# A change to a kernel

A Trainium2 kernel in Tile for eight cores. Each change is traced through the code before it is run; then its result is given, and at the end why.

## The inputs

From the reference program:

~~~python
kernel_name = 'mk_sandwich_d1_jaxref_r8_49f40a'
~~~

The reference program's inputs, by name, type and shape, before any split over the cores:

~~~text
L0_attn_x: bfloat16 [8, 512, 128]
L0_attn_w_qkv: bfloat16 [128, 6144]
L0_attn_w_out: bfloat16 [1024, 128]
L0_ffn_router_W: bfloat16 [128, 15]
L0_ffn_router_b: bfloat16 [15]
L0_ffn_sW1: bfloat16 [128, 128]
L0_ffn_sb1: bfloat16 [128]
L0_ffn_sW2: bfloat16 [128, 128]
L0_ffn_sb2: bfloat16 [128]
L0_ffn_eW1: bfloat16 [15, 128, 128]
L0_ffn_eb1: bfloat16 [15, 128]
L0_ffn_eW2: bfloat16 [15, 128, 128]
L0_ffn_eb2: bfloat16 [15, 128]
~~~

## The kernel

This version passes the check below.

~~~python
from contextlib import ExitStack
import concourse.bass as bass
import concourse.tile as tile
from concourse import mybir
from concourse.masks import make_identity
from concourse.kernels.custom_comms.mesh import tile_mesh_allgather_device
F32 = mybir.dt.float32
BF = mybir.dt.bfloat16
AF = mybir.ActivationFunctionType
ALU = mybir.AluOpType
AX = mybir.AxisListType
GROUPS = [list(range(8))]
ALL8 = ("core_a", "core_b", "hbm")
P = 128
NB = 4
H = 8
E = 15
SCALE = 128 ** -0.5
EPS = 1e-5
BIG = 1e30
def input_shard_spec():
    return {
        "L0_attn_x": (ALL8, None, None),
        "L0_attn_w_out": (ALL8, None),
    }
def kernel(tc, ins, outs):
    with ExitStack() as es:
        _body(tc, ins, outs, es)
def _body(tc, ins, outs, es):
    nc = tc.nc
    out = outs[0]
    x_in = ins["L0_attn_x"]
    wqkv = ins["L0_attn_w_qkv"]
    cst = es.enter_context(tc.tile_pool(name="cst", bufs=1))
    wk = es.enter_context(tc.tile_pool(name="wk", bufs=4))
    st = es.enter_context(tc.tile_pool(name="st", bufs=4))
    ps_s = es.enter_context(tc.tile_pool(name="ps_s", bufs=4, space=bass.MemoryType.PSUM))
    ps_e = es.enter_context(tc.tile_pool(name="ps_e", bufs=2, space=bass.MemoryType.PSUM))
    ps_c = es.enter_context(tc.tile_pool(name="ps_c", bufs=2, space=bass.MemoryType.PSUM))
    def mm_tile(shape, dt=F32, name="c"):
        return ps_c.tile(shape, dt, name=name, tag="c")
    def e_tile(shape, dt=F32, name="e"):
        return ps_e.tile(shape, dt, name=name, tag="e")
    def s_tile(shape, dt=F32, name="s"):
        return ps_s.tile(shape, dt, name=name, tag="s")
    x_sb = cst.tile([P, NB, 128], BF, name="x_sb")
    xv = x_in[0].rearrange("(b p) d -> p b d", p=P)
    nc.sync.dma_start(x_sb[:, 0:2, :], xv[:, 0:2, :])
    nc.scalar.dma_start(x_sb[:, 2:4, :], xv[:, 2:4, :])
    pid = nc.scalar.partition_id()
    wqu = cst.tile([P, 2, H * 128], BF, name="wqu")
    nc.sync.dma_start(wqu[:], wqkv[:, 0:2 * 1024].rearrange("k (t e) -> k t e", t=2))
    wown = cst.tile([P, 3, 128], BF, name="wown")
    nc.scalar.dma_start(
        wown[:],
        wqkv[:, 3072:6144].rearrange("k (t e) -> k t e", t=3)[:, :, bass.ds(pid * 128, 128)],
    )
    wvu = cst.tile([P, H * 128], BF, name="wvu")
    nc.sync.dma_start(wvu[:], wqkv[:, 2 * 1024:3 * 1024])
    wo = cst.tile([P, 128], BF, name="wo")
    nc.sync.dma_start(wo[:], ins["L0_attn_w_out"][:, :])
    b1r = cst.tile([E + 1, 128], BF, name="b1r")
    b2r = cst.tile([E + 1, 128], BF, name="b2r")
    rw = cst.tile([P, E], BF, name="rw")
    rb = cst.tile([1, E], BF, name="rb")
    w1 = cst.tile([P, E + 1, 128], BF, name="w1")
    w2 = cst.tile([P, E + 1, 128], BF, name="w2")
    ident = cst.tile([P, P], BF, name="ident")
    make_identity(nc, ident[:])
    nident = cst.tile([P, P], BF, name="nident")
    nc.gpsimd.tensor_scalar(nident[:], ident[:], -1.0, None, ALU.mult)
    ones = cst.tile([1, P], BF, name="ones")
    nc.vector.memset(ones[:], 1.0)
    mneg = cst.tile([P, NB, 128], BF, name="mneg")
    nc.gpsimd.memset(mneg[:], 0.0)
    nc.gpsimd.affine_select(mneg[:], mneg[:], pattern=[[0, NB], [-1, 128]], compare_op=ALU.is_gt, fill=-BIG, base=0, channel_multiplier=1)
    epst = cst.tile([P, 1], F32, name="epst")
    nc.vector.memset(epst[:], EPS)
    vo = cst.tile([P, NB, H, 130], BF, name="vo")
    nc.gpsimd.memset(vo[:, :, :, 128:130], 1.0)
    tl0 = nc.scalar.preload_act_table_set("natural_log_exp_and_others")
    def ln_scale(src, nb):
        stats = st.tile([P, nb, 6], F32, name="stats")
        mv = st.tile([P, nb, 2], F32, name="mv")
        for b in range(nb):
            nc.vector.bn_stats(stats[:, b, :], src(b))
        for b in range(nb):
            nc.vector.bn_aggr(mv[:, b, :], stats[:, b, :])
        lnv = st.tile([P, nb], F32, name="lnv")
        rstd = st.tile([P, nb], F32, name="rstd")
        nc.scalar.activation(lnv[:], mv[:, :, 1], AF.Ln, bias=epst[:])
        last = nc.scalar.activation(rstd[:], lnv[:], AF.Exp, scale=-0.5)
        return mv, rstd, last
    def ln_apply(dst, src, mv, rstd, nb):
        for b in range(nb):
            nc.vector.tensor_scalar(dst(b), src(b), mv[:, b, 0:1], rstd[:, b:b + 1], ALU.subtract, ALU.mult)
    wuT = cst.tile([P, 2, H * 128], BF, name="wuT")
    au = cst.tile([P, H * 128], BF, name="au")
    for g in range(2):
        gs = slice(g * 512, (g + 1) * 512)
        wuT_ps = s_tile([P, 2, 512], BF, "wuT_ps")
        for t in range(2):
            for k in range(4):
                nc.tensor.transpose(wuT_ps[:, t, k * 128:(k + 1) * 128], wqu[:, t, (g * 4 + k) * 128:(g * 4 + k + 1) * 128], ident[:])
        if g == 0:
            nc.vector.tensor_copy(wuT[:, :, gs], wuT_ps[:])
        else:
            nc.scalar.copy(wuT[:, :, gs], wuT_ps[:])
    xn = cst.tile([P, NB, 128], BF, name="xn")
    mv, rstd, last = ln_scale(lambda b: x_sb[:, b, :], NB)
    ln_apply(lambda b: xn[:, b, :], lambda b: x_sb[:, b, :], mv, rstd, NB)
    with tc.issue_after(last.ins):
        tl1 = nc.scalar.preload_act_table_set("silu_and_others")
    xnT_ps = mm_tile([P, 512], BF, "xnT_ps")
    for b in range(NB):
        nc.tensor.transpose(xnT_ps[:, b * 128:(b + 1) * 128], xn[:, b, :], ident[:])
    xnT = cst.tile([P, 512], BF, name="xnT")
    nc.vector.tensor_copy(xnT[:], xnT_ps[:])
    def make_au(g):
        gs = slice(g * 512, (g + 1) * 512)
        f = mm_tile([P, 512], F32, "f")
        for k in range(4):
            hs = slice((g * 4 + k) * 128, (g * 4 + k + 1) * 128)
            nc.tensor.matmul(f[:, k * 128:(k + 1) * 128], wuT[:, 0, hs], wuT[:, 1, hs], start=True, stop=True)
        with tc.issue_after(tl1.ins):
            nc.scalar.activation(au[:, gs], f[:], AF.Copy, scale=SCALE)
    make_au(0)
    wT_ps = mm_tile([P, 3, 128], BF, "wT_ps")
    for k in range(3):
        nc.tensor.transpose(wT_ps[:, k, :], wown[:, k, :], ident[:])
    wT = cst.tile([P, 3, 128], BF, name="wT")
    nc.vector.tensor_copy(wT[:], wT_ps[:])
    f_ps = mm_tile([P, 2, 128], F32, "f_ps")
    nc.tensor.matmul(f_ps[:, 0, :], wT[:, 0, :], wT[:, 1, :], start=True, stop=True)
    nc.tensor.matmul(f_ps[:, 1, :], wT[:, 2, :], wo[:], start=True, stop=True)
    mine = cst.tile([P, 2 * 128], BF, name="mine")
    nc.vector.tensor_scalar(mine[:, :128], f_ps[:, 0, :], SCALE, None, ALU.mult)
    nc.vector.tensor_copy(mine[:, 128:], f_ps[:, 1, :])
    every = cst.tile([P, H, 2 * 128], BF, name="every")
    tile_mesh_allgather_device(tc, every[:], mine[:], "R p f -> S p R f", replica_groups=GROUPS)
    make_au(1)
    def behind(t):
        nc.gpsimd.tensor_copy(t, every[0:1, 0, 0:1])
    behind(w1[0:1, 0, 0:1])
    behind(w2[0:1, 0, 0:1])
    behind(b1r[0:1, 0:1])
    nc.sync.dma_start(b1r[:E, :], ins["L0_ffn_eb1"][:, :])
    nc.sync.dma_start(b1r[E:E + 1, :], ins["L0_ffn_sb1"][None, :])
    nc.sync.dma_start(w1[:, :E, :], ins["L0_ffn_eW1"][:, :, :].rearrange("e d h -> d e h"))
    nc.sync.dma_start(w1[:, E, :], ins["L0_ffn_sW1"][:, :])
    nc.sync.dma_start(rw[:], ins["L0_ffn_router_W"][:, :])
    nc.sync.dma_start(rb[:], ins["L0_ffn_router_b"][None, :])
    nc.sync.dma_start(b2r[:E, :], ins["L0_ffn_eb2"][:, :])
    nc.sync.dma_start(b2r[E:E + 1, :], ins["L0_ffn_sb2"][None, :])
    nc.sync.dma_start(w2[:, :E, :], ins["L0_ffn_eW2"][:, :, :].rearrange("e d h -> d e h"))
    nc.sync.dma_start(w2[:, E, :], ins["L0_ffn_sW2"][:, :])
    vu = cst.tile([P, NB, H * 128], BF, name="vu")
    quT = cst.tile([P, H, 512], BF, name="quT")
    qT = cst.tile([P, H, 512], BF, name="qT")
    silT = cst.tile([P, H, 512], BF, name="silT")
    def copy_on(eng, dst, src):
        if eng == "act":
            with tc.issue_after(tl1.ins):
                nc.scalar.copy(dst, src)
        else:
            nc.vector.tensor_copy(dst, src)
    def proj(dst, w, h, eng, tile):
        m = tile([P, 512])
        nc.tensor.matmul(m[:], w, xnT[:], start=True, stop=True)
        copy_on(eng, dst[:, h, :], m[:])
    def qu_of(hp):
        for h in (2 * hp, 2 * hp + 1):
            proj(quT, au[:, h * 128:(h + 1) * 128], h, "dve", e_tile)
    def q_of(hp):
        for h in (2 * hp, 2 * hp + 1):
            proj(qT, every[:, h, 0:128], h, "dve", e_tile)
    def vu_of(hp, eng):
        hs = slice(hp * 256, hp * 256 + 256)
        for c in range(2):
            m = e_tile([P, 2, 256])
            for b in range(2):
                nc.tensor.matmul(m[:, b, :], xnT[:, (2 * c + b) * 128:(2 * c + b + 1) * 128], wvu[:, hs], start=True, stop=True)
            copy_on(eng, vu[:, 2 * c:2 * c + 2, hs], m[:])
    def v_of(b, eng):
        for g in range(2):
            m = mm_tile([P, 4, 128])
            nc.tensor.matmul(m[:], xnT[:, b * 128:(b + 1) * 128], every[:, g * 4:(g + 1) * 4, 128:256], start=True, stop=True)
            copy_on(eng, vo[:, b, g * 4:(g + 1) * 4, 0:128], m[:])
    def z_of(h):
        z = s_tile([P, 512])
        nc.tensor.matmul(z[:], ident[:], mneg[:], start=True, stop=False)
        for b in range(NB):
            sl = slice(b * 128, (b + 1) * 128)
            nc.tensor.matmul(z[:, sl], xnT[:, sl], quT[:, h, sl], start=False, stop=b == NB - 1)
        la = wk.tile([P, 512], BF, name="la")
        with tc.issue_after(tl1.ins):
            nc.scalar.activation(la[:], z[:], AF.Tanh, scale=0.5)
        la2 = wk.tile([P, 512], BF, name="la2")
        nc.vector.tensor_scalar(la2[:], la[:], 1.0, None, ALU.add)
        return la2
    def su_of(h, la3):
        su = s_tile([P, 512])
        for b in range(NB):
            sl = slice(b * 128, (b + 1) * 128)
            nc.tensor.matmul(su[:, sl], vu[:, b, h * 128:(h + 1) * 128], la3[:, sl], start=True, stop=True)
        sil = wk.tile([P, 512], BF, name="sil")
        with tc.issue_after(tl1.ins):
            last_silu = nc.scalar.activation(sil[:], su[:], AF.Silu, scale=0.5)
        nc.gpsimd.affine_select(silT[:, h, :], sil[:], pattern=[[0, NB], [1, 128]], compare_op=ALU.is_ge, fill=BIG, base=0, channel_multiplier=-1)
        return last_silu
    la = [None] * H
    qu_of(0)
    la[0] = z_of(0)
    vu_of(0, "act")
    la[1] = z_of(1)
    qu_of(1)
    for hp in range(4):
        h0 = 2 * hp
        if hp < 3:
            la[h0 + 2] = z_of(h0 + 2)
            vu_of(hp + 1, "act" if hp < 1 else "dve")
        su_of(h0, la[h0])
        if hp < 3:
            la[h0 + 3] = z_of(h0 + 3)
        if hp < 2:
            qu_of(hp + 2)
        last_silu = su_of(h0 + 1, la[h0 + 1])
    for hp in range(4):
        q_of(hp)
        v_of(hp, "act")
    with tc.issue_after(last_silu.ins):
        tl2 = nc.scalar.preload_act_table_set("natural_log_exp_and_others")
    es.enter_context(tc.issue_after(tl2.ins))
    def sil_sub(dst, h, b):
        nc.tensor.matmul(dst, nident[:], silT[:, h, b * 128:(b + 1) * 128], start=False, stop=True)
    NH = [4, 2, 1, 1]
    pT = [cst.tile([P, H // NH[i], i + 1, NH[i], 128], BF, name=f"pT{i}") for i in range(NB)]
    def scores(i):
        n = NH[i]
        for g in range(H // n):
            s = s_tile([P, i + 1, n, 128], name="s")
            hs = slice(g * n, g * n + n)
            for j in range(i + 1):
                nc.tensor.matmul(s[:, j, :, :], xnT[:, j * 128:(j + 1) * 128], qT[:, hs, i * 128:(i + 1) * 128], start=True, stop=j < i)
            nc.tensor.matmul(s[:, i, :, :], nident[:], silT[:, hs, i * 128:(i + 1) * 128], start=False, stop=True)
            nc.scalar.activation(pT[i][:, g, :, :, :], s[:], AF.Exp)
    HG = [[0, 1, 2], [3, 4, 5], [6, 7]]
    tmpP = cst.tile([P, H, NB, 128], BF, name="tmpP")
    rdall = cst.tile([P, NB, H], F32, name="rdall")
    def pv(i):
        for heads in HG:
            n = len(heads)
            o = e_tile([P, 3, 129])
            for k, h in enumerate(heads):
                for j in range(i + 1):
                    nc.tensor.matmul(o[:, k, :], pT[i][:, h // NH[i], j, h % NH[i], :], vo[:, j, h, 0:129], start=j == 0, stop=j == i)
            rd = rdall[:, i, heads[0]:heads[0] + n].unsqueeze(2)
            nc.vector.reciprocal(rd, o[:, :n, 128:129])
            nc.vector.tensor_tensor(tmpP[:, heads[0]:heads[0] + n, i, :], o[:, :n, 0:128], rd.to_broadcast([P, n, 128]), ALU.mult)
    x1 = cst.tile([P, NB, 128], F32, name="x1")
    fin = cst.tile([P, NB, 128], BF, name="fin")
    xtT = cst.tile([P, NB * 128], BF, name="xtT")
    cw = cst.tile([P, NB, E + 1], F32, name="cw")
    nc.gpsimd.memset(cw[:], 1.0)
    cwT = cst.tile([E + 1, NB * 128], BF, name="cwT")
    t3 = cst.tile([P, NB, 8], F32, name="t3")
    nc.gpsimd.memset(t3[:], 3.0e38)
    def residual_norm(src, base, dst, nb, eng):
        stats = st.tile([P, 2, 6], F32, name="stats_r")
        mv = st.tile([P, 2, 2], F32, name="mv_r")
        for b in range(nb):
            nc.vector.bn_stats(stats[:, b, :], src(b))
        for b in range(nb):
            nc.vector.bn_aggr(mv[:, b, :], stats[:, b, :])
        lnv = st.tile([P, 2], F32, name="lnv_r")
        rstd = st.tile([P, 2], F32, name="rstd_r")
        nc.scalar.activation(lnv[:, :nb], mv[:, :nb, 1], AF.Ln, bias=epst[:])
        nc.scalar.activation(rstd[:, :nb], lnv[:, :nb], AF.Exp, scale=-0.5)
        u = st.tile([P, 2, 128], F32, name="u")
        for b in range(nb):
            nc.vector.tensor_scalar(u[:, b, :], src(b), mv[:, b, 0:1], None, ALU.subtract)
        for b in range(nb):
            nc.vector.scalar_tensor_tensor(dst(b), u[:, b, :], rstd[:, b:b + 1], base(b), ALU.mult, ALU.add)
    def chain(b0, nb, eng):
        bank = mm_tile([P, 512], F32, "bank")
        acc = bank[:, 0:nb * 128]
        xtT_ps = bank[:, 256:256 + nb * 64].bitcast(BF)
        cwT_ps = bank[:E + 1, 384:384 + nb * 64].bitcast(BF)
        lg = bank[:, 0:nb * 16].rearrange("p (b e) -> p b e", b=nb)[:, :, 0:E]
        ts = slice(b0 * 128, (b0 + nb) * 128)
        for h in range(H):
            nc.tensor.matmul(acc, ident[:], tmpP[:, h, b0:b0 + nb, :].rearrange("p a b -> p (a b)"), start=h == 0, stop=h == H - 1)
        residual_norm(lambda b: acc[:, b * 128:(b + 1) * 128], lambda b: x_sb[:, b0 + b, :], lambda b: x1[:, b0 + b, :], nb, eng)
        xt = st.tile([P, 2, 128], BF, name="xt")
        mv, rstd, _ = ln_scale(lambda b: x1[:, b0 + b, :], nb)
        for b in range(nb):
            eng.tensor_scalar(xt[:, b, :], x1[:, b0 + b, :], mv[:, b, 0:1], rstd[:, b:b + 1], ALU.subtract, ALU.mult)
        for b in range(nb):
            nc.tensor.transpose(xtT_ps[:, b * 128:(b + 1) * 128], xt[:, b, :], ident[:])
        nc.scalar.copy(xtT[:, ts], xtT_ps)
        for b in range(nb):
            nc.tensor.matmul(lg[:, b, :], xtT[:, (b0 + b) * 128:(b0 + b + 1) * 128], rw[:], start=True, stop=False)
            nc.tensor.matmul(lg[:, b, :], ones[:], rb[:], start=False, stop=True)
        top = st.tile([P, 2, 8], F32, name="top")
        rest = st.tile([P, 2, E], F32, name="rest")
        nmx = st.tile([P, 2], F32, name="nmx")
        ex = st.tile([P, 2, E], F32, name="ex")
        den = st.tile([P, 2], F32, name="den")
        rd = st.tile([P, 2], F32, name="rd2")
        sel = st.tile([P, 2, E], F32, name="sel")
        for b in range(nb):
            nc.vector.max(top[:, b, :], lg[:, b, :])
        nc.vector.tensor_scalar(nmx[:, :nb], top[:, :nb, 0], -1.0, None, ALU.mult)
        for b in range(nb):
            nc.scalar.activation(ex[:, b, :], lg[:, b, :], AF.Exp, bias=nmx[:, b:b + 1], accum_out=den[:, b:b + 1])
        nc.gpsimd.tensor_copy(t3[:, b0:b0 + nb, 0:3], top[:, :nb, 0:3])
        for b in range(nb):
            nc.vector.match_replace(rest[:, b, :], t3[:, b0 + b, :], lg[:, b, :], 3.0e38)
        nc.vector.reciprocal(rd[:, :nb], den[:, :nb])
        nc.vector.scalar_tensor_tensor(sel[:, :nb, :], rest[:, :nb, :], 3.0e38, ex[:, :nb, :], ALU.is_ge, ALU.mult)
        nc.vector.tensor_tensor(cw[:, b0:b0 + nb, 0:E], sel[:, :nb, :], rd[:, :nb].unsqueeze(2).to_broadcast([P, nb, E]), ALU.mult)
        cwb = st.tile([P, 2, E + 1], BF, name="cwb")
        nc.gpsimd.tensor_copy(cwb[:, :nb, :], cw[:, b0:b0 + nb, :])
        for b in range(nb):
            nc.tensor.transpose(cwT_ps[:, b * 128:(b + 1) * 128], cwb[:, b, :], ident[:])
        nc.scalar.copy(cwT[:, ts], cwT_ps)
    half = cst.tile([E + 1, 1], F32, name="half")
    nc.gpsimd.memset(half[:], 1.0)
    nc.gpsimd.affine_select(half[:], half[:], pattern=[[0, 1]], compare_op=ALU.is_ge, fill=0.0, base=7, channel_multiplier=-1)
    nb1 = cst.tile([P, E + 1], F32, name="nb1")
    b1c = cst.tile([P, E + 1], F32, name="b1c")
    b2x = cst.tile([E + 1, 128], BF, name="b2x")
    def biases():
        t = mm_tile([P, E + 1], BF, "b1T_ps")
        nc.tensor.transpose(t[:], b1r[:], ident[:E + 1, :E + 1])
        b1T = cst.tile([P, E + 1], BF, name="b1T")
        nc.vector.tensor_copy(b1T[:], t[:])
        nc.vector.tensor_copy(b1c[:], t[:])
        nc.vector.tensor_scalar(nb1[:], t[:], -1.0, None, ALU.mult)
        w = mm_tile([P, E + 1], F32, "bw_ps")
        for e in range(E + 1):
            nc.tensor.matmul(w[:, e:e + 1], w2[:, e, :], b1T[:, e:e + 1], start=True, stop=True)
        bw = cst.tile([P, E + 1], BF, name="bw")
        nc.vector.tensor_copy(bw[:], w[:])
        t2 = mm_tile([E + 1, P], BF, "bwT_ps")
        nc.tensor.transpose(t2[:], bw[:], ident[:])
        nc.vector.scalar_tensor_tensor(b2x[:], t2[:], half[:], b2r[:], ALU.mult, ALU.add)
    hT = cst.tile([P, E + 1, NB * 128], BF, name="hT")
    hS = cst.tile([P, E + 1, 3 * 128], BF, name="hS")
    cwB = {nb: cst.tile([P, E + 1, nb * 128], BF, name=f"cwB{nb}") for nb in (1, 2)}
    cwD = {nb: nc.dram_tensor(f"cwD{nb}", [E + 1, nb * 128], BF) for nb in (1, 2)}
    def spread(b0, nb):
        nc.sync.dma_start(cwD[nb][:, :], cwT[:, b0 * 128:(b0 + nb) * 128])
        nc.sync.dma_start(cwB[nb][:].rearrange("p e t -> p (e t)"), cwD[nb][:, :].rearrange("e t -> (e t)").partition_broadcast(P))
    def scaled(b0, nb):
        ts = slice(b0 * 128, (b0 + nb) * 128)
        for e0 in range(0, E + 1, 4):
            nc.vector.tensor_tensor(hS[:, e0:e0 + 4, ts], hT[:, e0:e0 + 4, ts], cwB[nb][:, e0:e0 + 4, :], ALU.mult)
    def finish_scaled(b0, nb, eng):
        y = mm_tile([P, nb, 128], F32, "y")
        for b in range(nb):
            t = slice((b0 + b) * 128, (b0 + b + 1) * 128)
            nc.tensor.matmul(y[:, b, :], cwT[:, t], b2r[:], start=True, stop=False)
            for e in range(E + 1):
                nc.tensor.matmul(y[:, b, :], hS[:, e, t], w2[:, e, :], start=False, stop=e == E)
        residual_norm(lambda b: y[:, b, :], lambda b: x1[:, b0 + b, :], lambda b: fin[:, b0 + b, :], nb, eng)
    ytmp = cst.tile([P, E + 1, NB, 128], BF, name="ytmp")
    def hidden(b0, nb, eng):
        bs = slice(b0 * 128, (b0 + nb) * 128)
        w = nb * 128
        per = 512 // w
        for g in range((E + 1) // per):
            m = s_tile([P, per, w])
            e0 = g * per
            for i in range(per):
                nc.tensor.matmul(m[:, i, :], w1[:, e0 + i, :], xtT[:, bs], start=True, stop=True)
            if eng == "a" or (eng == "m" and g >= 2):
                for i in range(per):
                    nc.scalar.activation(hT[:, e0 + i, bs], m[:, i, :], AF.Relu, bias=b1c[:, e0 + i:e0 + i + 1])
            else:
                nc.vector.tensor_tensor(hT[:, e0:e0 + per, bs], m[:], nb1[:, e0:e0 + per].unsqueeze(2).to_broadcast([P, per, w]), ALU.max)
    def combine(b, engs):
        for g in range(4):
            m = s_tile([P, 4, 128])
            for i in range(4):
                e = g * 4 + i
                nc.tensor.matmul(m[:, i, :], hT[:, e, b * 128:(b + 1) * 128], w2[:, e, :], start=True, stop=True)
            if engs[g] == "a":
                for i in range(4):
                    e = g * 4 + i
                    nc.scalar.activation(ytmp[:, e, b, :], m[:, i, :], AF.Copy, scale=cw[:, b, e:e + 1])
            else:
                nc.vector.tensor_tensor(ytmp[:, g * 4:g * 4 + 4, b, :], m[:], cw[:, b, g * 4:g * 4 + 4].unsqueeze(2).to_broadcast([P, 4, 128]), ALU.mult)
    def finish(b0, nb, b2, eng):
        bs = slice(b0, b0 + nb)
        y = mm_tile([P, nb, 128], F32, "y")
        for e in range(E + 1):
            nc.tensor.matmul(y[:], ident[:], ytmp[:, e, bs, :], start=e == 0, stop=False)
        for b in range(nb):
            nc.tensor.matmul(y[:, b, :], cwT[:, (b0 + b) * 128:(b0 + b + 1) * 128], b2[:], start=False, stop=b == nb - 1)
        residual_norm(lambda b: y[:, b, :], lambda b: x1[:, b0 + b, :], lambda b: fin[:, b0 + b, :], nb, eng)
    gats = {}
    def gather(b0, nb):
        if (b0, nb) not in gats:
            gats[b0, nb] = nc.dram_tensor(f"gat{b0}_{nb}", [8, nb * 128, 128], BF)
        gat = gats[b0, nb]
        src = fin[:, b0:b0 + nb, :]
        dst = gat[:, :, :].rearrange("r (b p) d -> p r b d", p=P)
        tile_mesh_allgather_device(tc, dst, src, "R p b d -> S p R b d", replica_groups=GROUPS)
        nc.sync.dma_start(out[:, b0 * 128:(b0 + nb) * 128, :].rearrange("r t d -> r (t d)"), gat[:, :, :].rearrange("r t d -> r (t d)"))
    def attention_with_max():
        for i in range(NB):
            w = (i + 1) * 128
            bs = slice(i * 128, w)
            for h in range(H):
                s = s_tile([P, 512], F32, "s")
                nc.tensor.matmul(s[:, :w], qT[:, h, bs], xnT[:, :w], start=True, stop=False)
                nc.tensor.matmul(s[:, bs], silT[:, h, bs], nident[:], start=False, stop=True)
                mx = st.tile([P, 1], F32, name="mx")
                nc.vector.reduce_max(mx[:], s[:, :w], axis=AX.X)
                nmx = st.tile([P, 1], F32, name="nmx_s")
                nc.vector.tensor_scalar(nmx[:], mx[:], -1.0, None, ALU.mult)
                pe = wk.tile([P, 512], BF, name="pe")
                nc.scalar.activation(pe[:, :w], s[:, :w], AF.Exp, bias=nmx[:])
                pe_ps = mm_tile([P, 512], BF, "pe_ps")
                for j in range(i + 1):
                    nc.tensor.transpose(pe_ps[:, j * 128:(j + 1) * 128], pe[:, j * 128:(j + 1) * 128], ident[:])
                peT = wk.tile([P, 512], BF, name="peT")
                nc.vector.tensor_copy(peT[:, :w], pe_ps[:, :w])
                o = e_tile([P, 129])
                for j in range(i + 1):
                    nc.tensor.matmul(o[:], peT[:, j * 128:(j + 1) * 128], vo[:, j, h, 0:129], start=j == 0, stop=j == i)
                rd = st.tile([P, 1], F32, name="rd_s")
                nc.vector.reciprocal(rd[:], o[:, 128:129])
                nc.vector.tensor_scalar(tmpP[:, h, i, :], o[:, 0:128], rd[:], None, ALU.mult)
    def unsafe():
        low = st.tile([P, NB * H], F32, name="low")
        okc = cst.tile([P, 1], F32, name="okc")
        flat = rdall[:].rearrange("p a b -> p (a b)")
        nc.vector.tensor_scalar(low[:], flat, 1.0e-30, None, ALU.is_ge)
        good = st.tile([P, NB * H], F32, name="good")
        nc.vector.scalar_tensor_tensor(good[:], flat, 1.0e20, low[:], ALU.is_le, ALU.mult)
        nc.vector.reduce_sum(okc[:], good[:], axis=AX.X)
        okb = cst.tile([P, 2], BF, name="okb")
        nc.vector.tensor_copy(okb[:], okc[:].to_broadcast([P, 2]))
        oks = cst.tile([P, 8, 2], BF, name="oks")
        tile_mesh_allgather_device(tc, oks[:], okb[:], "R p f -> S p R f", replica_groups=GROUPS)
        return oks
    def read_flag(oks):
        tot = e_tile([1, 16], F32, "tot")
        nc.tensor.matmul(tot[:], onec[:], oks[:].rearrange("p a b -> p (a b)"), start=True, stop=True)
        least = st.tile([1, 1], F32, name="least")
        nc.vector.tensor_reduce(least[:], tot[:], axis=AX.X, op=ALU.min)
        flag = cst.tile([1, 1], mybir.dt.int32, name="flag")
        nc.vector.tensor_scalar(flag[:], least[:], NB * H * 128 - 0.5, None, ALU.is_lt)
        return nc.values_load(flag[0:1, 0:1], min_val=0, max_val=1)
    onec = cst.tile([P, 1], BF, name="onec")
    nc.gpsimd.memset(onec[:], 1.0)
    scores(0)
    pv(0)
    scores(1)
    pv(1)
    biases()
    chain(0, 2, nc.vector)
    spread(0, 2)
    scores(2)
    pv(2)
    chain(2, 1, nc.vector)
    spread(2, 1)
    scores(3)
    pv(3)
    chain(3, 1, nc.vector)
    oks = unsafe()
    hidden(0, 2, "a")
    scaled(0, 2)
    finish_scaled(0, 2, nc.vector)
    gather(0, 2)
    hidden(2, 1, "a")
    scaled(2, 1)
    finish_scaled(2, 1, nc.vector)
    gather(2, 1)
    flag = read_flag(oks)
    hidden(3, 1, "m")
    combine(3, "vavv")
    finish(3, 1, b2x, nc.vector)
    gather(3, 1)
    with tc.If(flag != 0, preferred_fallthrough_block=False, name="fallback"):
        attention_with_max()
        for b0 in (0, 2):
            chain(b0, 2, nc.vector)
            hidden(b0, 2, "a")
            combine(b0, "vvvv")
            combine(b0 + 1, "vvvv")
            finish(b0, 2, b2r, nc.vector)
            gather(b0, 2)
~~~

## The check

Each version is built for the chip and then run in the instruction-level simulator with its race detector on. The run must end, and the outputs must be finite and agree with the reference within bounds. A version can fail by a data race, a semaphore race, a deadlock, NaN or inf, wrong values, a read of memory that it has not written, or a refusal by the build. The simulator fills memory that was never written with NaN and refuses most reads of bytes that still belong to an earlier tile. Tile gives a tile its slot at its first write; tiles of one tag take their slots in the order in which the code first writes them, while other ready work may be reordered; a deadlock over slots is found when the kernel is built.

## Change 1, to the kernel above

~~~diff
--- before.py
+++ after.py
@@ -364,7 +364,7 @@
             for e in range(E + 1):
                 nc.tensor.matmul(y[:, b, :], hS[:, e, t], w2[:, e, :], start=False, stop=e == E)
         residual_norm(lambda b: y[:, b, :], lambda b: x1[:, b0 + b, :], lambda b: fin[:, b0 + b, :], nb, eng)
-    ytmp = cst.tile([P, E + 1, NB, 128], BF, name="ytmp")
+    ytmp = cst.tile([P, E + 1, 128], BF, name="ytmp")
     def hidden(b0, nb, eng):
         bs = slice(b0 * 128, (b0 + nb) * 128)
         w = nb * 128
@@ -388,26 +388,24 @@
             if engs[g] == "a":
                 for i in range(4):
                     e = g * 4 + i
-                    nc.scalar.activation(ytmp[:, e, b, :], m[:, i, :], AF.Copy, scale=cw[:, b, e:e + 1])
+                    nc.scalar.activation(ytmp[:, e, :], m[:, i, :], AF.Copy, scale=cw[:, b, e:e + 1])
             else:
-                nc.vector.tensor_tensor(ytmp[:, g * 4:g * 4 + 4, b, :], m[:], cw[:, b, g * 4:g * 4 + 4].unsqueeze(2).to_broadcast([P, 4, 128]), ALU.mult)
-    def finish(b0, nb, b2, eng):
-        bs = slice(b0, b0 + nb)
+                nc.vector.tensor_tensor(ytmp[:, g * 4:g * 4 + 4, :], m[:], cw[:, b, g * 4:g * 4 + 4].unsqueeze(2).to_broadcast([P, 4, 128]), ALU.mult)
+    def finish(b0, b2, eng):
+        nb = 1
         y = mm_tile([P, nb, 128], F32, "y")
         for e in range(E + 1):
-            nc.tensor.matmul(y[:], ident[:], ytmp[:, e, bs, :], start=e == 0, stop=False)
+            nc.tensor.matmul(y[:], ident[:], ytmp[:, e:e + 1, :], start=e == 0, stop=False)
         for b in range(nb):
             nc.tensor.matmul(y[:, b, :], cwT[:, (b0 + b) * 128:(b0 + b + 1) * 128], b2[:], start=False, stop=b == nb - 1)
         residual_norm(lambda b: y[:, b, :], lambda b: x1[:, b0 + b, :], lambda b: fin[:, b0 + b, :], nb, eng)
-    gats = {}
+    gats = [cst.tile([64, 8, 2, 128], BF, name=f"gat{b}") for b in range(NB)]
     def gather(b0, nb):
-        if (b0, nb) not in gats:
-            gats[b0, nb] = nc.dram_tensor(f"gat{b0}_{nb}", [8, nb * 128, 128], BF)
-        gat = gats[b0, nb]
-        src = fin[:, b0:b0 + nb, :]
-        dst = gat[:, :, :].rearrange("r (b p) d -> p r b d", p=P)
-        tile_mesh_allgather_device(tc, dst, src, "R p b d -> S p R b d", replica_groups=GROUPS)
-        nc.sync.dma_start(out[:, b0 * 128:(b0 + nb) * 128, :].rearrange("r t d -> r (t d)"), gat[:, :, :].rearrange("r t d -> r (t d)"))
+        for b in range(b0, b0 + nb):
+            tile_mesh_allgather_device(tc, gats[b][:], fin[:, b, :], "R (a q) d -> S a R q d", sizes={"q": 2}, replica_groups=GROUPS)
+            nc.sync.dma_start(
+                out[:, b * 128:(b + 1) * 128, :].rearrange("r (a q) d -> a r (q d)", q=2),
+                gats[b][:].rearrange("a r q d -> a r (q d)"))
     def attention_with_max():
         for i in range(NB):
             w = (i + 1) * 128
@@ -482,14 +480,14 @@
     flag = read_flag(oks)
     hidden(3, 1, "m")
     combine(3, "vavv")
-    finish(3, 1, b2x, nc.vector)
+    finish(3, b2x, nc.vector)
     gather(3, 1)
     with tc.If(flag != 0, preferred_fallthrough_block=False, name="fallback"):
         attention_with_max()
         for b0 in (0, 2):
             chain(b0, 2, nc.vector)
             hidden(b0, 2, "a")
-            combine(b0, "vvvv")
-            combine(b0 + 1, "vvvv")
-            finish(b0, 2, b2r, nc.vector)
+            for b in (b0, b0 + 1):
+                combine(b, "vvvv")
+                finish(b, b2r, nc.vector)
             gather(b0, 2)
~~~

### Trace

1. Hunks in order.
   - `ytmp` goes from `[P, 16, 4, 128]` to `[P, 16, 128]` BF, in pool `cst`.
   - `combine` writes `ytmp[:, e, :]` or `ytmp[:, g*4:g*4+4, :]`.
   - `finish` loses its `nb` parameter, fixes `nb = 1` and reads `ytmp[:, e:e + 1, :]` into tag "c" of `ps_c`.
   - `gats` becomes four SBUF tiles `[64, 8, 2, 128]` BF in `cst`, in place of DRAM tensors.
   - `gather` does one allgather and one store per block b.
   - The main call becomes `finish(3, b2x, nc.vector)`.
   - The fallback runs combine and finish per block, then `gather(b0, 2)`.

2. Space. `ytmp` falls from 16384 to 4096 B per partition. Each `gats` tile is 8\*2\*128\*2 = 4096 B, so four take 16384 B, and a 64-partition tile still reserves its bytes on all partitions. Net growth is 4096 B. Is the total close to the limit?
   - Inputs, weights, masks and `vo`, from `x_sb` to `vo`: about 27072 B.
   - `wuT`, `au`, `xn`, `xnT`, `wT`, `mine`, `every`: 13568, giving 40640.
   - `vu`, `quT`, `qT`, `silT`: 32768, giving 73408.
   - `pT` is 2048+4096+6144+8192 = 20480, giving 93888. `tmpP` 8192 gives 102080.
   - `rdall`, `x1`, `fin`, `xtT`, `cw`, `cwT`, `t3`: 5632. Small bias and flag tiles: about 500. Running total about 108212.
   - `hT` 16384, `hS` 12288, `cwB` 12288, giving about 149172.
   - `ytmp` 4096 and `gats` 16384, giving about 169652.
   - `wk`: five tags of 1024 B times 4 bufs, 20480. `st`: about 2880 B times 4, 11520.
   - Total about 201652 B. The Trainium skill's SBUF page gives about 208 KiB usable, 212992 B, so about 11 KiB remain. Any staging inside the allgather helper is unseen. The printed allocations fit. Had `ytmp` kept its old size, the sum would be about 213940 and would not fit, so the shrink pays for the new tiles.

3. `ytmp` in the main path. `combine(3, "vavv")`: g = 0 writes e 0..3 by VectorE from `m[:]` `[P, 4, 128]` into `[P, 4, 128]`; g = 1 writes e 4..7 one at a time by ScalarE; g = 3 writes 12..15. All 16 rows are written before `finish` reads them. Shapes agree, and no GpSimd instruction touches PSUM.

4. `finish(3, b2x)`. `y` is `[P, 1, 128]`; the moving operand `ytmp[:, e:e + 1, :]` is `[P, 1, 128]`. At e = 0 start=True, at e = 7 and e = 15 start=False, stop=False. The last matmul, b = 0, uses `cwT[:, 384:512]` with stop=True. That is one accumulation group in one bank, and `residual_norm` reads `y[:, 0, :]` and writes `fin[:, 3, :]`. Values are unchanged.

5. Does sharing `ytmp` between blocks lose data in the fallback? Order for b0 = 0: combine(0), finish(0), combine(1), finish(1). Each finish consumes all 16 rows before the next combine in program order, and Tile tracks the write-after-read on the tile. `y` takes one of two "c" slots and is released after `residual_norm`. `finish(b, b2r, ...)` passes three arguments to three parameters. Nothing is left open here.

6. `gather(0, 2)` now runs b = 0 and b = 1. Source `fin[:, b, :]` is `[128, 128]`, written by `finish_scaled(0, 2)` before the gather. Pattern `"R (a q) d -> S a R q d"` with q = 2 gives a = 64, so the destination is `[64, 8, 2, 128]`, matching the tile. Partition p = 2a + q of rank R lands at `gats[b][a, R, q, :]`. The calls `gather(2, 1)` and `gather(3, 1)` run b = 2 and b = 3 once each, so all four tiles are filled in the main path.

7. Is the source a legal SBUF pattern? Splitting its partition axis literally gives [[2 rows, 64], [1 row, 2], [1, 128]], whose second dim steps a whole partition. The skill's DMA page warns that such an SBUF-side pattern builds but mis-addresses: q = 1 would read partition 2a past row b, that is, block b+1's bytes, or bytes beyond `fin` for b = 3. But this split is a merging one: 64 steps of two rows around 2 steps of one row is exactly [[1 row, 128], [1, 128]], the original slice with partitions only in dim 0. On the destination, q has step 128 and d has length 128, so they form one run: [[partition, 64], [1, 256]]. Both sides then name 16384 elements in the same order, each with partition steps in dim 0 alone. Whether the helper or the descriptor builder emits the merged form is left out of the printed lines. This is a real risk, not a shown fault.

8. The destination side. Step 7's form starts at rank offset R\*256 elements in the row; for R = 7 it covers 1792..2047 of 2048, inside the tile. No element is named twice, since each rank owns its own R slice. The same helper already gathers into SBUF in `every[:]` and `oks[:]`, with a free-dimension R, so SBUF as target is a form it takes.

9. The store. `out[:, b*128:(b+1)*128, :]` as `"r (a q) d -> a r (q d)"`: a steps 256 elements, r steps one core's 512\*128 = 65536, (q d) is 256 contiguous. The SBUF side is a, r, (q d) with steps partition, 256, 1. Both shapes are `[64, 8, 256]`. For r = 3, a = 5, q = 1 the token is b\*128 + 11, which came from partition 11 of rank 3. The mapping is right. The store was BF to `out` before and still is, so SP needs no cast. Its read of `gats[b]` depends on the gather's write through tile tracking.

10. Reuse of `gats[b]` in the fallback: a peer's fallback write must wait for this core's store. Within the core, Tile sees the store as a reader of the tile that the second gather overwrites. The peers' ready handshake lies inside the helper and is not shown. The branch is entered only when `flag` is 1, i.e. when the reciprocal of some denominator leaves 1e-30..1e20, on values this change does not alter.

11. The list comprehension gives each `gats` tile its own name, so each has its own slot with bufs=1 and no release is awaited: no slot cycle arises. Main-path output gathers go from three to four, and nothing printed holds a semaphore across them.

12. Weighing. Compute is equivalent, space fits with about 11 KiB left, and the store's index map is exact. The riskiest new access is the source of `tile_mesh_allgather_device(tc, gats[b][:], fin[:, b, :], ...)`; what supports it is that `(a q)` merges back to the plain partition walk and `q d` is contiguous in the tile `[64, 8, 2, 128]`. If that merging fails, odd tokens would come out wrong or the build would refuse the pattern. The forecast is a pass, with that doubt kept.

Verdict before the run: it passes the check (chance of passing: 66 in 100).

### Result

The version passed the check.

## Why change 1 passed

A near version read memory that it had not written, or went out of bounds:

~~~text
concourse.bass_interp.WorkerFailure: Worker process crashed during simulation: 2 (exit code 1), 3 (exit code 1), 4 (exit code 1), 5 (exit code 1), 6 (exit code 1), 7 (exit code 1)
Worker 2 raised ValueError: gat0_538: access pattern [[16384, 8], [1, 16384]] at element offset 0, with 2-byte elements, spans bytes [0, 32768) of each partition, counted from the tensor's first byte there, but the tensor's bytes there are [0, 2048). On trn2 a run past the end does not wrap into the next partition: it lands on whatever is allocated after the tensor in the same one. Keep the access inside the tensor, or allocate one tensor that covers the whole range
[cut]
~~~

From that version to this one:

~~~diff
--- before.py
+++ after.py
@@ -400,12 +400,11 @@
             nc.tensor.matmul(y[:, b, :], cwT[:, (b0 + b) * 128:(b0 + b + 1) * 128], b2[:], start=False, stop=b == nb - 1)
         residual_norm(lambda b: y[:, b, :], lambda b: x1[:, b0 + b, :], lambda b: fin[:, b0 + b, :], nb, eng)
-    gats = [cst.tile([P, 8, 128], BF, name=f"gat{b}") for b in range(NB)]
+    gats = [cst.tile([64, 8, 2, 128], BF, name=f"gat{b}") for b in range(NB)]
     def gather(b0, nb):
         for b in range(b0, b0 + nb):
-            gat = gats[b]
-            tile_mesh_allgather_device(tc, gat[:], fin[:, b, :], "R (a q) d -> S (R a) q d", sizes={"q": 8}, replica_groups=GROUPS)
+            tile_mesh_allgather_device(tc, gats[b][:], fin[:, b, :], "R (a q) d -> S a R q d", sizes={"q": 2}, replica_groups=GROUPS)
             nc.sync.dma_start(
-                out[:, b * 128:(b + 1) * 128, :].rearrange("r (a q) d -> r a (q d)", q=8),
-                gat[:].rearrange("(r a) q d -> r a (q d)", r=8))
+                out[:, b * 128:(b + 1) * 128, :].rearrange("r (a q) d -> a r (q d)", q=2),
+                gats[b][:].rearrange("a r q d -> a r (q d)"))
     def attention_with_max():
         for i in range(NB):
~~~

The likeliest place to break was the partition layout of `gats`. The deciding rule is on the SBUF and DMA skill pages, and the message repeats it: partitions come from dim 0 alone, and a later run stays in its partition.

The near version put R and a together on the partitions. Its store read `gat[:].rearrange("(r a) q d -> r a (q d)", r=8)`. There r steps 16 partitions of 1024 elements, 16384, and a with (q d) folds into 16\*1024 = 16384 contiguous elements. That is exactly `[[16384, 8], [1, 16384]]`: 32768 bytes claimed from a 2048-byte row. The message names the tensor but not the instruction, so the store is the likely reader.

Here `[64, 8, 2, 128]` leaves only a on the partitions. `"a r q d -> a r (q d)"` has steps 2048, 256 and 1, and each row uses 8\*256 = 2048 elements, 4096 bytes, exactly the tile's row. Each rank's landing area is 256 elements inside it.

The source `fin[:, b, :]` still splits partitions by `(a q)`. Its steps, 1024 over 64 and 512 over 2, describe one walk of 128 partitions of 512 elements. The pass fits that reading, but the helper's own pattern is not printed. The second gather of each block, in the fallback, is not shown to have run.

On a chip. No chip run of this version is shown, and a pass in the simulator leaves that open.

The trace in hindsight. The forecast was right. Steps 8 and 9 decided it: "steps partition, 256, 1" keeps everything but a inside a row of 2048 elements. Step 7 has one false statement: a literal q = 1 would read "block b+1's bytes, or bytes beyond `fin` for b = 3". The step is one row, 512 elements, so it would lie beyond `fin` for every b. The pass settles the doubt about the source merging for the simulator, and shows that space sufficed. Step 2's staging, step 7's emitted form and step 10's peer handshake rested on unprinted helper lines. Step 10's reuse stays open, since no printed result shows the fallback entered.

To carry over. When a gather buffer moves from DRAM to SBUF, write out the steps of each access on it: only dim 0 may step partitions, and the extent of all later dims must fit in the tile's own row. In a plain DMA, a split partition axis is not sound merely because its steps describe one uniform walk of partitions: the near version's `(r a)` did, and its a still folded with (q d) and ran past the row.
